# A change to a kernel

A Trainium2 kernel in Tile for eight cores. Each change is traced through the code before it is run; then its result is given, and at the end why.

## The inputs

From the reference program:

~~~python
kernel_name = 'mk_adaln_ffn_d1_seqx_r8_1d7a0b'
~~~

The reference program's inputs, by name, type and shape, before any split over the cores:

~~~text
x: bfloat16 [8, 128, 256]
cond_2048: bfloat16 [8, 256]
L0_cond_Wq: bfloat16 [128, 128]
L0_cond_Wo: bfloat16 [128, 128]
L0_ffn_gate_w: bfloat16 [32, 256]
L0_ffn_w1: bfloat16 [32, 256, 176]
L0_ffn_w2: bfloat16 [32, 176, 256]
L0_ffn_w3: bfloat16 [32, 256, 176]
L0_ffn_sw1: bfloat16 [256, 352]
L0_ffn_sw2: bfloat16 [352, 256]
L0_ffn_sw3: bfloat16 [256, 352]
~~~

## The kernel

This version passes the check below.

~~~python
from contextlib import ExitStack
import ml_dtypes
import numpy as np
from concourse import bass, mybir
from concourse.libnrt import (
    PhysicalAddress,
    get_dma_mask_from_physical,
    logical_to_physical_core_id,
)
BF = mybir.dt.bfloat16
F32 = mybir.dt.float32
ACT = mybir.ActivationFunctionType
ALU = mybir.AluOpType
AX = mybir.AxisListType
POOL = mybir.EngineType.Pool
NEG = -1e30
SAFE = 240.0
def input_shard_spec():
    m = ("core_a", "core_b", "hbm")
    return {
        "x": (m, None, None),
        "cond_2048": (m, None),
        "L0_ffn_w1": ("hbm", None, None),
        "L0_ffn_w3": ("hbm", None, None),
        "L0_ffn_w2": (("core_b", "hbm"), None, None),
    }
def _phys(lg, node):
    return logical_to_physical_core_id(lg, node & 1, trn_type="TRN2")
def _sync(tc, a, b):
    tc.add_manual_dep(
        a.ins,
        b.ins.name,
        mybir.DependencyInfo(mybir.DependencyClass.Sync, mybir.DependencyReason.DATA),
        reason="order of loads",
    )
def kernel(tc, ins, outs):
    nc = tc.nc
    out = outs[0]
    x, cond = ins["x"], ins["cond_2048"]
    Wq, Wo = ins["L0_cond_Wq"], ins["L0_cond_Wo"]
    gw = ins["L0_ffn_gate_w"]
    w1, w2, w3 = ins["L0_ffn_w1"], ins["L0_ffn_w2"], ins["L0_ffn_w3"]
    sw1, sw2, sw3 = ins["L0_ffn_sw1"], ins["L0_ffn_sw2"], ins["L0_ffn_sw3"]
    lt = np.repeat(np.tril(np.ones((8, 8)), -1), 128, axis=1).astype(ml_dtypes.bfloat16)
    lt_d = nc.inline_tensor(lt, name="lt_d")
    with ExitStack() as st:
        cp = st.enter_context(tc.sbuf_pool(name="cp", bufs=1))
        wp = st.enter_context(tc.sbuf_pool(name="wp", bufs=1))
        wk = st.enter_context(tc.sbuf_pool(name="wk", bufs=3))
        pp = st.enter_context(tc.psum_pool(name="pp", bufs=1))
        def ring(shape, dt, name):
            return pp.tile(shape, dt, tag="r", name=name, bufs=6)
        x_sb = cp.tile([128, 256], BF, name="x_sb")
        wq_sb = cp.tile([128, 128], BF, name="wq_sb")
        wo_sb = cp.tile([128, 128], BF, name="wo_sb")
        mcol = cp.tile([128, 2], BF, name="mcol")
        mrow = cp.tile([1, 256], BF, name="mrow")
        gw_sb = cp.tile([32, 256], BF, name="gw_sb")
        lt_sb = cp.tile([1, 8, 128], BF, name="lt_sb")
        warm = cp.tile([1, 2], F32, name="warm")
        nc.sync.dma_start(out=wq_sb[:], in_=Wq[:, :])
        nc.sync.dma_start(out=x_sb[:], in_=x[0])
        nc.sync.dma_start(out=wo_sb[:], in_=Wo[:, :])
        ident = cp.tile([128, 128], BF, name="ident")
        tri = cp.tile([128, 128], BF, name="tri")
        ones = cp.tile([128, 128], BF, name="ones")
        wqT = cp.tile([128, 8, 32], BF, name="wqT")
        th = cp.tile([128, 32], F32, name="th")
        wqc = cp.tile([128, 128], BF, name="wqc")
        v_sb = cp.tile([128, 2, 8, 17], BF, name="v_sb")
        s1 = wp.tile([128, 2, 352], BF, name="s1")
        s3 = wp.tile([128, 2, 352], BF, name="s3")
        s2 = wp.tile([128, 3, 256], BF, name="s2")
        W1 = [wp.tile([128, 2, 8, 176], BF, name=f"w1_{b}") for b in range(4)]
        W3 = [wp.tile([128, 2, 8, 176], BF, name=f"w3_{b}") for b in range(4)]
        W2 = [wp.tile([128, 11, 256], BF, name=f"w2_{b}") for b in range(4)]
        S2 = wp.tile([128, 11, 256], BF, name="S2")
        ST = [wp.tile([128, 2, 2, 2, 2, 176], BF, name=f"st{b}") for b in range(4)]
        every = cp.tile([1, 8, 32], BF, name="every")
        yall = [cp.tile([128, 4, 256], BF, name=f"yall{g}") for g in range(2)]
        for g in range(2):
            nc.vector.memset(yall[g][:], 0.0)
        nc.gpsimd.memset(ones[:], 1.0)
        nc.gpsimd.dma_start(out=mcol[:], in_=cond[0].rearrange("(p j) -> p j", j=2))
        nc.gpsimd.affine_select(
            out=ident[:], in_=ones[:], pattern=[[-1, 128]], compare_op=ALU.is_equal,
            fill=0.0, base=0, channel_multiplier=1,
        )
        nc.gpsimd.dma_start(out=mrow[:], in_=cond[:, :])
        nc.gpsimd.dma_start(out=gw_sb[:], in_=gw[:, :])
        cc = st.enter_context(
            tc.collective(
                replica_groups=[list(range(8))],
                shared_outs=[every[:], yall[0][:], yall[1][:]] + [t[:] for t in W1 + W3 + W2],
                sems=16,
            )
        )
        landed = {}
        def load(key, out_, in_):
            d = nc.sync.dma_start(out=out_, in_=in_)
            done = list(landed.values())
            if len(done) >= 4:
                _sync(tc, d, done[-4])
            landed[key] = d
        def stage(b):
            for k, w in enumerate((w1, w3)):
                for q in range(2):
                    e0 = 8 * q + 2 * b
                    load(
                        (b, k, q),
                        ST[b][:, k, q],
                        w[e0 : e0 + 2].rearrange("e (p j) i -> p e (j i)", j=2),
                    )
        w2v = w2.rearrange("e i d -> (e i) d").rearrange("(p m) d -> p m d", m=11)
        stage(0)
        load("s1", s1[:], sw1[:, :].rearrange("(p j) i -> p j i", j=2))
        load("s3", s3[:], sw3[:, :].rearrange("(p j) i -> p j i", j=2))
        load("d0", S2[0:64], w2v[0:64])
        stage(1)
        stage(2)
        load("s2a", s2[:, 0:2], sw2[0:256].rearrange("(m p) d -> p m d", p=128))
        load("s2b", s2[0:96, 2], sw2[256:352])
        load("d1", S2[64:128], w2v[64:128])
        stage(3)
        cs, ls, ys = cc.sems[0], cc.sems[1], cc.sems[2:4]
        ws, vs = (cc.sems[4:8], cc.sems[8:12]), cc.sems[12:16]
        def to(arm, q):
            r = arm.logical % 8
            p = PhysicalAddress.from_phys(_phys(arm.logical - r + q, arm.node_id_4))
            return dict(rid=p.rid, pnc=p.pnc)
        def share(seq):
            for arm in tc.SwitchCoreId([POOL], n=256):
                r = arm.logical % 8
                z, q4 = r & 1, r & 3
                for kind, b in seq:
                    if kind == "d":
                        pieces = [
                            (
                                [bass.Src(S2[32 * b : 32 * b + 32])],
                                [
                                    bass.Dst(
                                        W2[b][32 * q4 : 32 * q4 + 32],
                                        write_sem=vs[b].sem,
                                        **to(arm, c),
                                    )
                                    for c in (r, r ^ 1, r ^ 2, r ^ 3)
                                ],
                            )
                        ]
                    else:
                        pieces = [
                            (
                                [bass.Src(ST[b][:, kind, q, e, j])],
                                [
                                    bass.Dst(
                                        (W1, W3)[kind][b][:, j, 4 * z + 2 * q + e],
                                        write_sem=ws[kind][b].sem,
                                        **to(arm, c),
                                    )
                                    for c in (r, r ^ 1)
                                ],
                            )
                            for q in range(2)
                            for e in range(2)
                            for j in range(2)
                        ]
                    cc.remote_dma_fused(
                        [bass.RemoteDMATransfer(pieces=pieces, dma_engine_mask=0xFFFF)],
                        local_sem=ls,
                    )
            for kind, b in seq:
                if kind == "d":
                    cc.wait_inc(vs[b], 64, acquire=[W2[b][:]])
                else:
                    cc.wait_inc(ws[kind][b], 32, acquire=[(W1, W3)[kind][b][:]])
        share([(0, 0)])
        share([(1, 0)])
        pid = nc.gpsimd.partition_id()
        nc.gpsimd.dma_start(
            out=lt_sb[:], in_=lt_d[bass.ds(pid, 1), :].rearrange("o (r p) -> o r p", p=128)
        )
        nc.gpsimd.affine_select(
            out=tri[:], in_=ones[:], pattern=[[1, 128]], compare_op=ALU.is_gt,
            fill=0.0, base=0, channel_multiplier=-1,
        )
        share([("d", 0), ("d", 1)])
        share([(0, 1)])
        share([(1, 1)])
        st.enter_context(
            tc.manual_schedule(
                engines={mybir.EngineType.PE, mybir.EngineType.Activation, mybir.EngineType.DVE}
            )
        )
        nc.vector.memset(warm[:], 0.0)
        nc.scalar.activation(warm[:], warm[:], ACT.Exp)
        nc.vector.memset(wqT[:], 0.0)
        def idle(n):
            for _ in range(n):
                nc.tensor.matmul(dm[:], lhsT=ones[:], rhs=ones[:], start=True, stop=True)
        qT = [cp.tile([128, 2, 128], BF, name=f"qT{u}") for u in range(2)]
        ctxT = cp.tile([128, 2, 128], BF, name="ctxT")
        cT = cp.tile([128, 2, 128], BF, name="cT")
        PA = cp.tile([128, 4, 2, 2, 128], BF, name="PA")
        PB = cp.tile([128, 4, 2, 128], BF, name="PB")
        PC = cp.tile([128, 4, 2, 128], BF, name="PC")
        woT = cp.tile([128, 128], BF, name="woT")
        gwT = cp.tile([128, 2, 32], BF, name="gwT")
        rec = cp.tile([128, 2, 8], F32, name="rec")
        ctxn = cp.tile([128, 2, 8, 16], BF, name="ctxn")
        nmrow = cp.tile([1, 256], BF, name="nmrow")
        xs = cp.tile([128, 1], F32, name="xs")
        xsb = cp.tile([128, 1], BF, name="xsb")
        sq = cp.tile([128, 16, 16], F32, name="sq")
        sqh = cp.tile([128, 16], F32, name="sqh")
        sqm = cp.tile([128, 1], BF, name="sqm")
        big = cp.tile([1, 1], F32, name="big")
        flag = cp.tile([1, 1], mybir.dt.int32, name="flag")
        vmc = cp.tile([128, 1], BF, name="vmc")
        vw = cp.tile([1, 128], BF, name="vw")
        def small(shape, dt, name, tag="m"):
            return pp.tile(shape, dt, tag=tag, name=name)
        dm = small([128, 128], F32, "dm", "c")
        idle(17)
        tp = ring([128, 128], BF, "tp")
        nc.tensor.transpose(tp[:], wq_sb[:], ident[:])
        nc.vector.tensor_copy(wqT[:, :, 0:16], tp[:].rearrange("p (h c) -> p h c", c=16))
        nc.scalar.copy(wqc[:], tp[:])
        idle(4)
        for u in range(2):
            t = ring([128, 256], F32, "qp")
            nc.tensor.matmul(
                t[:],
                lhsT=wqT[:, 4 * u : 4 * u + 4, :].rearrange("p h c -> p (h c)"),
                rhs=x_sb[:].rearrange("d (p j) -> d j p", j=2),
                start=True,
                stop=True,
            )
            eng = nc.scalar.copy if u == 0 else nc.vector.tensor_copy
            eng(qT[u][:].rearrange("p j q -> p (j q)"), t[:])
        vp = ring([128, 2, 8, 16], F32, "vp")
        for t in range(2):
            nc.tensor.matmul(vp[:, t], lhsT=x_sb[:, t::2], rhs=wqc[:], start=True, stop=True)
        nc.scalar.activation(sq[:], vp[:].rearrange("p t h c -> p (t h) c"), ACT.Square)
        wop = small([128, 128], BF, "wop")
        nc.tensor.transpose(wop[:], wo_sb[:], ident[:])
        nc.scalar.copy(woT[:], wop[:])
        sA = [ring([128, 2, 256], F32, "sA") for _ in range(4)]
        for u in range(2):
            for i in range(4):
                nc.tensor.matmul(
                    sA[i][:, u],
                    lhsT=qT[u][32 * i : 32 * i + 32, 0],
                    rhs=qT[u][32 * i : 32 * i + 32].rearrange("p j q -> p (j q)"),
                    start=True,
                    stop=True,
                )
        idle(5)
        for i in range(4):
            nc.scalar.activation(
                PA[:, i].rearrange("p u j q -> p u (j q)"), sA[i][:], ACT.Exp, scale=0.25
            )
        nc.vector.tensor_reduce(sqh[:], sq[:], AX.X, ALU.add)
        nc.vector.tensor_reduce(sqm[:], sqh[:], AX.X, ALU.max)
        sqp = small([1, 128], F32, "sqp")
        nc.tensor.matmul(sqp[:], lhsT=sqm[:], rhs=ident[:], start=True, stop=True)
        for t in range(2):
            nc.vector.tensor_scalar(
                v_sb[:, t, :, 0:16], vp[:, t], mcol[:, t : t + 1], None, ALU.mult
            )
        nc.vector.tensor_reduce(big[:], sqp[:], AX.X, ALU.max)
        for t in range(2):
            nc.vector.tensor_scalar(
                v_sb[:, t, :, 16:17],
                mcol[:, t : t + 1].unsqueeze(1).broadcast_to([128, 8, 1]),
                1e-37,
                None,
                ALU.max,
            )
        nc.vector.tensor_scalar(flag[:], big[:], SAFE, None, ALU.is_gt)
        nc.vector.tensor_reduce(xs[:], x_sb[:], AX.X, ALU.add)
        nc.vector.tensor_scalar(nmrow[:], mrow[:], -1.0, 1.0, ALU.mult, ALU.add)
        nc.vector.tensor_scalar_mul(xsb[:], xs[:], 1.0 / 256.0)
        sB = [ring([128, 2, 128], F32, "sB") for _ in range(4)]
        def scores_b(ii):
            for u in range(2):
                for i in ii:
                    nc.tensor.matmul(
                        sB[i][:, u],
                        lhsT=qT[u][32 * i : 32 * i + 32, 1],
                        rhs=qT[u][32 * i : 32 * i + 32, 1],
                        start=True,
                        stop=True,
                    )
        def flip(pc, ii):
            for k, i in enumerate(ii):
                for u in range(2):
                    nc.tensor.transpose(pc[:, k, u], PA[:, i, u, 1], ident[:])
        def unload(pc, ii):
            n = len(ii)
            nc.vector.tensor_copy(PC[:, ii[0] : ii[0] + n], pc[:, 0:n])
        scores_b([0, 1])
        idle(4)
        pc0 = small([128, 2, 2, 128], BF, "pc0")
        flip(pc0, [0, 1])
        unload(pc0, [0, 1])
        vmp = ring([128, 1], F32, "vmp")
        pc2 = ring([128, 1, 2, 128], BF, "pc2")
        flip(pc2, [2])
        nc.tensor.matmul(vmp[:], lhsT=wqc[:], rhs=xsb[:], start=True, stop=True)
        nc.vector.tensor_copy(vmc[:], vmp[:])
        scores_b([2, 3])
        for i in range(4):
            nc.scalar.activation(PB[:, i], sB[i][:], ACT.Exp, scale=0.25)
        idle(5)
        pc3 = ring([128, 1, 2, 128], BF, "pc3")
        flip(pc3, [3])
        vwp = ring([1, 128], F32, "vwp")
        nc.tensor.matmul(vwp[:], lhsT=vmc[:], rhs=woT[:], start=True, stop=True)
        idle(5)
        unsafe = nc.values_load(
            flag[:],
            engines=(
                mybir.EngineType.PE,
                mybir.EngineType.Activation,
                mybir.EngineType.DVE,
            ),
            skip_runtime_bounds_check_because="the flag is only compared with zero",
        )
        unload(pc2, [2])
        unload(pc3, [3])
        with tc.If(unsafe):
            negm = cp.tile([1, 2, 128], BF, name="negm")
            fb = cp.tile([128, 2, 128], F32, name="fb")
            fl = cp.tile([128, 2, 128], F32, name="fl")
            fm = cp.tile([128, 1], F32, name="fm")
            fp = cp.tile([128, 2, 128], BF, name="fp")
            nc.vector.tensor_scalar(
                negm[:], mrow[:].rearrange("o (p j) -> o j p", j=2), -4 * NEG, 4 * NEG,
                ALU.mult, ALU.add,
            )
            fbp = small([128, 2, 128], F32, "fbp")
            nc.tensor.matmul(fbp[:], lhsT=ones[0:1, :], rhs=negm[:], start=True, stop=True)
            nc.vector.tensor_copy(fb[:], fbp[:])
            for j in range(2):
                for i in range(4):
                    for u in range(2):
                        fs = small([128, 2, 128], F32, "fs")
                        nc.tensor.matmul(
                            fs[:],
                            lhsT=qT[u][32 * i : 32 * i + 32, j],
                            rhs=qT[u][32 * i : 32 * i + 32],
                            start=True,
                            stop=True,
                        )
                        nc.vector.tensor_add(fl[:], fs[:], fb[:])
                        nc.vector.tensor_reduce(fm[:], fl[:], AX.XY, ALU.max)
                        nc.vector.tensor_scalar_mul(fm[:], fm[:], -0.25)
                        nc.scalar.activation(fp[:], fl[:], ACT.Exp, bias=fm[:], scale=0.25)
                        ft = small([128, 2, 128], BF, "ft")
                        for kt in range(2):
                            nc.tensor.transpose(ft[:, kt], fp[:, kt], ident[:])
                        last = PC if j == 0 else PB
                        nc.vector.tensor_copy(PA[:, i, u, j], ft[:, 0])
                        nc.vector.tensor_copy(last[:, i, u], ft[:, 1])
        nc.vector.tensor_copy(vw[:], vwp[:])
        cps = [ring([128, 8, 32], F32, "cps0"), ring([128, 8, 32], F32, "cps1")]
        def context(j):
            for i in range(4):
                for u in range(2):
                    h = 4 * u + i
                    last = PC if j == 0 else PB
                    for kt, l in enumerate((PA[:, i, u, j], last[:, i, u])):
                        nc.tensor.matmul(
                            cps[j][:, h, 0:17],
                            lhsT=l,
                            rhs=v_sb[:, kt, h],
                            start=kt == 0,
                            stop=kt == 1,
                        )
        def normalize(j):
            nc.vector.reciprocal(rec[:, j], cps[j][:, :, 16])
            nc.vector.scalar_tensor_tensor(
                ctxn[:, j],
                cps[j][:, :, 0:16],
                mcol[:, j : j + 1],
                rec[:, j].unsqueeze(2).broadcast_to([128, 8, 16]),
                ALU.mult,
                ALU.mult,
            )
        def turn(j, copy):
            ctp = ring([128, 128], BF, "ctp")
            nc.tensor.transpose(ctp[:], ctxn[:, j].rearrange("p h c -> p (h c)"), ident[:])
            copy(ctxT[:, j], ctp[:])
        def project(j, copy):
            nc.tensor.matmul(
                cps_[j][:], lhsT=ctxT[:, j], rhs=woT[:], start=False, stop=True
            )
            copy(cT[:, j], cps_[j][:])
        nc.scalar.activation(warm[:], warm[:], ACT.Silu)
        context(0)
        normalize(0)
        context(1)
        gwp = ring([128, 2, 32], BF, "gwp")
        for j in range(2):
            nc.tensor.transpose(gwp[:, j], gw_sb[:, j::2], ident[0:32, 0:32])
        cps_ = [ring([128, 128], F32, f"cp{j}") for j in range(2)]
        for j in range(2):
            nc.tensor.matmul(
                cps_[j][:], lhsT=nmrow[:, j::2], rhs=vw[:], start=True, stop=False
            )
        turn(0, nc.scalar.copy)
        idle(3)
        normalize(1)
        nc.vector.tensor_copy(gwT[:], gwp[:])
        turn(1, nc.scalar.copy)
        project(0, nc.vector.tensor_copy)
        idle(2)
        project(1, nc.scalar.copy)
        groups = [(-1, [0, 1, 2])]
        for b in range(4):
            groups += [(b, [0, 1, 2, 3]), (b, [4, 5, 6, 7]), (b, [8, 9, 10])]
        H = {}
        def lhs_of(gi, w, m, j):
            b = groups[gi][0]
            if b < 0:
                nn = 96 if m == 2 else 128
                return (s1, s3)[w][:, j, 128 * m : 128 * m + nn], nn
            return (W1, W3)[w][b][:, j].rearrange("p e i -> p (e i)")[:, m::11], 128
        def up(gi, js, w):
            b, ms = groups[gi]
            if (gi, w) not in H:
                H[gi, w] = ring([128, 4, 128], F32, "hp")
            hp = H[gi, w]
            for j in js:
                for k, m in enumerate(ms):
                    lhs, nn = lhs_of(gi, w, m, j)
                    nc.tensor.matmul(
                        hp[0:nn, k],
                        lhsT=lhs,
                        rhs=cT[:, j],
                        start=j == 0 and k == 0,
                        stop=j == 1,
                        skip_group_check=True,
                    )
        HH = {}
        def act(gi):
            b, ms = groups[gi]
            n = len(ms)
            h1, h3 = H[gi, 0], H[gi, 1]
            sg = wk.tile([128, 4, 128], BF, tag="sg", name="sg")
            hh = wk.tile([128, 4, 128], BF, tag="hh", name="hh", bufs=13)
            cuts = [(slice(0, 128), slice(0, n))]
            if b < 0:
                cuts = [(slice(0, 128), slice(0, 2)), (slice(0, 96), slice(2, 3))]
            for sl, kk in cuts:
                nc.scalar.activation(sg[sl, kk], h1[sl, kk], ACT.Silu)
                nc.vector.tensor_mul(hh[sl, kk], sg[sl, kk], h3[sl, kk])
            HH[gi] = hh
        def gated(gi):
            b, ms = groups[gi]
            n = len(ms)
            h1, h3 = H[gi, 0], H[gi, 1]
            sg = wk.tile([128, 4, 128], BF, tag="sg", name="sg")
            hh = wk.tile([128, 4, 128], BF, tag="hh", name="hh", bufs=13)
            nc.scalar.activation(sg[:, :n], h1[:, :n], ACT.Silu)
            nc.vector.tensor_mul(
                hh[:, :n], h3[:, :n], G[:, b].unsqueeze(1).broadcast_to([128, n, 128])
            )
            nc.vector.tensor_mul(hh[:, :n], hh[:, :n], sg[:, :n])
            HH[gi] = hh
        top = cp.tile([128, 8], F32, name="top")
        rep = cp.tile([128, 32], F32, name="rep")
        ex = cp.tile([128, 32], F32, name="ex")
        es_ = cp.tile([128, 1], F32, name="es_")
        mask = cp.tile([128, 32], BF, name="mask")
        cnt = cp.tile([1, 32], BF, name="cnt")
        gate = cp.tile([128, 32], BF, name="gate")
        keep = cp.tile([128, 32], F32, name="keep")
        G = cp.tile([128, 4, 128], BF, name="G")
        gexp = cp.tile([128, 4, 8, 16], BF, name="gexp")
        mine = cp.tile([128, 256], BF, name="mine")
        up(0, [0], 0)
        up(0, [0], 1)
        rl = small([128, 32], F32, "rl")
        for j in range(2):
            nc.tensor.matmul(rl[:], lhsT=cT[:, j], rhs=gwT[:, j], start=j == 0, stop=j == 1)
        up(0, [1], 0)
        up(0, [1], 1)
        up(1, [0], 0)
        nc.vector.max(out=top[:], in_=rl[:])
        nc.vector.tensor_scalar(th[:], rl[:], top[:, 0:1], 0.5, ALU.subtract, ALU.mult)
        nc.scalar.activation(th[:], th[:], ACT.Tanh)
        nc.vector.memset(top[:, 6:8], 3e38)
        nc.vector.match_replace(
            out=rep[:], in_to_replace=top[:], in_values=rl[:], imm_value=-3e38
        )
        nc.vector.tensor_tensor(mask[:], rep[:], rl[:], ALU.not_equal)
        ct_ps = small([1, 32], F32, "ct_ps")
        up(1, [1], 0)
        up(1, [0], 1)
        nc.tensor.matmul(ct_ps[:], lhsT=ones[:, 0:1], rhs=mask[:], start=True, stop=True)
        nc.vector.tensor_copy(cnt[:], ct_ps[:])
        up(1, [1], 1)
        inc = cc.remote_dma_broadcast_einops(
            every[:], cnt[:], remote_sem=cs, repeat="R p f -> S p R f", local_sem=ls
        )
        cc.wait_inc(cs, inc, acquire=[every[:]])
        share([(0, 2)])
        share([(1, 2)])
        share([("d", 2), ("d", 3)])
        share([(0, 3)])
        share([(1, 3)])
        for w in (0, 1):
            up(2, [0, 1], w)
        act(0)
        for w in (0, 1):
            up(3, [0, 1], w)
        act(1)
        nc.vector.tensor_scalar(rep[:], th[:], -1.0, 1.0, ALU.mult, ALU.add)
        nc.vector.reciprocal(rep[:], rep[:])
        nc.vector.scalar_tensor_tensor(ex[:], th[:], 1.0, rep[:], ALU.add, ALU.mult)
        nc.vector.tensor_reduce(es_[:], ex[:], AX.X, ALU.add)
        nc.vector.reciprocal(es_[:], es_[:])
        for w in (0, 1):
            up(4, [0, 1], w)
        act(2)
        def weigh(gi):
            b, ms = groups[gi]
            n = len(ms)
            hh = HH[gi]
            if b >= 0:
                nc.vector.tensor_mul(
                    hh[:, :n], hh[:, :n], G[:, b].unsqueeze(1).broadcast_to([128, n, 128])
                )
        yps = [None, None]
        def deliver(cols, last):
            for arm in tc.SwitchCoreId([POOL], n=256):
                r = arm.logical % 8
                dst = _phys(arm.logical - r, arm.node_id_4)
                p = PhysicalAddress.from_phys(dst)
                cc.remote_dma(
                    yall[r // 4][:, r % 4, cols],
                    mine[:, cols],
                    remote_sem=ys[r // 4],
                    pid=p.pnc,
                    routing_id=p.rid,
                    dma_engine_mask=get_dma_mask_from_physical(arm.pa.phys, dst),
                )
                if r == 0 and last:
                    for g in range(2):
                        tot = 0
                        for q in range(4 * g, 4 * g + 4):
                            ps = _phys(arm.logical + q, arm.node_id_4)
                            tot += bin(get_dma_mask_from_physical(ps, dst)).count("1")
                        cc.wait_inc(ys[g], 2 * tot, acquire=[yall[g][:]])
        def begin(half, tag):
            yps[half] = small([128, 128], F32, f"yp{half}", tag)
            nc.tensor.matmul(
                yps[half][:],
                lhsT=ident[:],
                rhs=x_sb[:, 128 * half : 128 * half + 128],
                start=True,
                stop=False,
            )
        def down(gi, half):
            b, ms = groups[gi]
            hh, n = HH[gi], len(ms)
            for k, m in enumerate(ms):
                if b < 0:
                    nn = 96 if m == 2 else 128
                    l, r = hh[0:nn, k], s2[0:nn, m]
                else:
                    l, r = hh[:, k], W2[b][:, m]
                nc.tensor.matmul(
                    yps[half][:],
                    lhsT=l,
                    rhs=r[:, 128 * half : 128 * half + 128],
                    start=False,
                    stop=gi == len(groups) - 1 and k == n - 1,
                )
        ps_ = small([128, 32], F32, "ps_")
        nc.tensor.matmul(ps_[:], lhsT=tri[:], rhs=mask[:], start=True, stop=False)
        act(3)
        for r in range(8):
            nc.tensor.matmul(
                ps_[:], lhsT=lt_sb[:, r], rhs=every[:, r], start=False, stop=r == 7
            )
        for w in (0, 1):
            up(5, [0, 1], w)
        nc.vector.scalar_tensor_tensor(keep[:], ps_[:], 256.0, mask[:], ALU.is_lt, ALU.mult)
        nc.vector.scalar_tensor_tensor(gate[:], ex[:], es_[:], keep[:], ALU.mult, ALU.mult)
        for e in range(2):
            nc.vector.tensor_copy(
                gexp[:, :, e::2],
                gate[:]
                .rearrange("p (q b e) -> p b q e", b=4, e=2)[:, :, :, e : e + 1]
                .broadcast_to([128, 4, 4, 16]),
            )
        act(4)
        up(6, [0, 1], 0)
        gps = small([128, 4, 128], F32, "gps")
        for b in range(4):
            nc.tensor.matmul(
                gps[:, b],
                lhsT=gexp[:, b].rearrange("p e i -> p (e i)"),
                rhs=ident[:],
                start=True,
                stop=True,
            )
        act(5)
        up(6, [0, 1], 1)
        nc.scalar.copy(G[:], gps[:])
        weigh(1)
        begin(0, "c")
        down(0, 0)
        weigh(2)
        act(6)
        up(7, [0, 1], 0)
        up(7, [0, 1], 1)
        begin(1, "m")
        down(0, 1)
        weigh(3)
        weigh(4)
        for half in range(2):
            down(1, half)
        for half in range(2):
            down(2, half)
        gated(7)
        for half in range(2):
            down(3, half)
        weigh(5)
        for half in range(2):
            down(4, half)
        for gi in (8, 9):
            up(gi, [0, 1], 1)
            up(gi, [0, 1], 0)
            if gi == 8:
                weigh(6)
            gated(gi)
            for half in range(2):
                down(gi - 3, half)
        for gi in (10, 11, 12):
            up(gi, [0, 1], 1)
            up(gi, [0, 1], 0)
            gated(gi)
            if gi == 10:
                for half in range(2):
                    down(7, half)
        for half, gis in ((0, (8, 9, 10, 11)), (1, (8, 9)), (0, (12,)), (1, (10, 11, 12))):
            for gi in gis:
                down(gi, half)
        ov = out.rearrange("r p f -> p r f")
        for half in range(2):
            cols = slice(128 * half, 128 * half + 128)
            nc.scalar.copy(mine[:, cols], yps[half][:])
            deliver(cols, half == 1)
        nc.scalar.dma_start(out=ov[:, 0], in_=mine[:])
        nc.sync.dma_start(out=ov[:, 1:4], in_=yall[0][:, 1:4])
        nc.scalar.dma_start(out=ov[:, 4:8], in_=yall[1][:])
        cc.wait_inc(
            ls,
            192 + nc.gpsimd.remote_dma_broadcast_local_sem_inc,
            acquire_for_writing=[S2[:], cnt[:]] + [t[:] for t in ST],
            block_collective=True,
        )
~~~

## The check

Each version is built for the chip and then run in the instruction-level simulator with its race detector on. The run must end, and the outputs must be finite and agree with the reference within bounds. A version can fail by a data race, a semaphore race, a deadlock, NaN or inf, wrong values, a read of memory that it has not written, or a refusal by the build. The simulator fills memory that was never written with NaN and refuses most reads of bytes that still belong to an earlier tile. Tile gives a tile its slot at its first write; tiles of one tag take their slots in the order in which the code first writes them, while other ready work may be reordered; a deadlock over slots is found when the kernel is built.

## Change 1, to the kernel above

~~~diff
--- before.py
+++ after.py
@@ -538,13 +538,15 @@
                 r = arm.logical % 8
                 dst = _phys(arm.logical - r, arm.node_id_4)
                 p = PhysicalAddress.from_phys(dst)
+                mask = get_dma_mask_from_physical(arm.pa.phys, dst)
                 cc.remote_dma(
                     yall[r // 4][:, r % 4, cols],
                     mine[:, cols],
                     remote_sem=ys[r // 4],
                     pid=p.pnc,
                     routing_id=p.rid,
-                    dma_engine_mask=get_dma_mask_from_physical(arm.pa.phys, dst),
+                    dma_engine_mask=mask,
+                    local_sem=ls,
                 )
                 if r == 0 and last:
                     for g in range(2):
@@ -553,6 +555,15 @@
                             ps = _phys(arm.logical + q, arm.node_id_4)
                             tot += bin(get_dma_mask_from_physical(ps, dst)).count("1")
                         cc.wait_inc(ys[g], 2 * tot, acquire=[yall[g][:]])
+                if last:
+                    cc.wait_inc(
+                        ls,
+                        192
+                        + nc.gpsimd.remote_dma_broadcast_local_sem_inc
+                        + 2 * bin(mask).count("1"),
+                        acquire_for_writing=[S2[:], cnt[:], mine[:]] + [t[:] for t in ST],
+                        block_collective=True,
+                    )
         def begin(half, tag):
             yps[half] = small([128, 128], F32, f"yp{half}", tag)
             nc.tensor.matmul(
@@ -657,9 +668,3 @@
         nc.scalar.dma_start(out=ov[:, 0], in_=mine[:])
         nc.sync.dma_start(out=ov[:, 1:4], in_=yall[0][:, 1:4])
         nc.scalar.dma_start(out=ov[:, 4:8], in_=yall[1][:])
-        cc.wait_inc(
-            ls,
-            192 + nc.gpsimd.remote_dma_broadcast_local_sem_inc,
-            acquire_for_writing=[S2[:], cnt[:]] + [t[:] for t in ST],
-            block_collective=True,
-        )
~~~

### Trace

1. The diff, in order.
 - Hunk 1, in `deliver`: a Python name `mask` is bound per arm to `get_dma_mask_from_physical(arm.pa.phys, dst)`. It is passed as `dma_engine_mask`, and `local_sem=ls` is added to the `cc.remote_dma` that reads `mine[:, cols]`. `ls` is `cc.sems[1]`.
 - Hunk 2, in `deliver`: when `last`, every arm runs `cc.wait_inc(ls, 192 + bcast + 2 * popcount(mask))`. It acquires `S2`, `cnt`, `mine` and the four `ST` tiles for writing, with `block_collective=True`.
 - Hunk 3: the old final wait on `ls`, after the output DMAs, is removed. No tile, tag, bank or shape changes.

2. Name `mask`. The kernel already has `mask = cp.tile([128, 32], BF, name="mask")`, read by `ct_ps`, `ps_` and `keep`. Does the new assignment overwrite it? `deliver` is a nested function without `nonlocal`, so its `mask` is local. `deliver` reads no tile called `mask`, and the local is bound at the top of each arm, before both uses. The routing mask is the same value as before.

3. Count on `ls` before the deliveries. The `share` calls are (0,0); (1,0); d0 and d1; (0,1); (1,1); then (0,2); (1,2); d2 and d3; (0,3); (1,3). That makes 8 weight transfers and 4 down transfers, so 12 calls of `remote_dma_fused`, each with `dma_engine_mask=0xFFFF` and `local_sem=ls`. 12 x 16 = 192, the printed constant. The broadcast of `cnt` adds `remote_dma_broadcast_local_sem_inc`. The removed wait used exactly this sum.

4. New increments. `deliver(cols, False)` runs for half 0 and `deliver(cols, True)` for half 1, so each core issues two `remote_dma` with the same source tile, destination tile and mask. What does one add to `ls`? The receiving side shows the scale: `tot` sums popcounts over four senders, and the root waits `2 * tot` for two halves, so one delivery adds one per engine in the mask remotely. The fused transfers give 16 locally for 16 mask bits, the same rule on the local side. The Trainium skill's DMA page says the completion semaphore counts participating engines, each posting +1 after its data. On that rule two deliveries add 2 x popcount, matching the new term. If a mask has 16 bits the target is 192 + bcast + 32; if 4 bits, 192 + bcast + 8. The builder's local increment for a plain `remote_dma` is not printed, so this rests on the two visible analogies.

5. Can a wrong set of increments meet the wait? The target equals the sum of every increment ever aimed at `ls` on that core: 12 fused, 1 broadcast, 2 deliveries. No subset reaches it, so reaching it means everything landed. There is still only one wait on `ls` per executed path, and it follows both deliveries. Had the old wait stayed with the old total, delivery increments could have filled in for an unfinished transfer; hunk 3 removes it.

6. Does every increment come before the wait in issue? Pool is not in `manual_schedule`, so Tile may reorder it. The wait sits in the arm after the second `remote_dma`, and that send reads `mine[:, 128:256]`, written by `nc.scalar.copy` from `yps[1]`. That accumulator needs the weights of all four batches, acquired by the waits after every `share`, and `G`, which depends on `every` and thus on the broadcast. The acquire of `S2`, `ST` and `cnt` also follows the sends reading them. The first delivery's half precedes in the code.

7. Deadlock across cores. Arm r = 0 first waits on `ys[0]` and `ys[1]`, then on `ls`. Ranks 1 to 7 wait on `ls` only, which their own transfers raise without needing an action by rank 0 after its `ys` wait. Rank 0's own delivery is issued ahead of both waits. In the last arm on rank 0: two sends issued, `ys` waits met by all eight senders, `ls` met by local completions. No cycle appears.

8. Could per-arm waits add up while building? `SwitchCoreId` emits arms in turn, and if `wait_inc` kept one running Python total, arm 1 would wait for a doubled value and hang. The passing code has `wait_inc(ys[g], ...)` only for r = 0, so in an eight-core run it exercises a single arm and does not settle this. The treatment of per-arm waits and of `block_collective=True` inside an arm is not printed. Nothing printed shows accumulation; the existing wait shows only that an acquire inside an arm builds. This remains a residual risk.

9. Effect of acquiring `mine` for writing. Afterwards `nc.scalar.dma_start(out=ov[:, 0], in_=mine[:])` reads `mine`. Is the data still there? No instruction writes `mine` after the copies; the acquire only orders accesses. The output DMA may now wait for Pool, which waits for sends already in flight. ACT has only its output DMAs after this, so no Pool wait depends on them. Concurrent reading by sends and the output DMA would be harmless in any case.

10. Removed block and its companions. The former wait kept `S2`, `ST` and `cnt` from reuse before the sends ended; the moved one acquires the same tiles plus `mine`. The last writes to `ST` and `S2` are the staged loads, long before. The three output DMAs touch none of them, and `yall` is still acquired on rank 0 ahead of the reads. On other ranks `yall` holds the zeros from `memset`, as before.

11. Legality and space. The additions are semaphore waits and increments on Pool with SBUF sources; no PSUM operand reaches GpSimd or a DMA. No bytes are added.

12. Weighing. The riskiest access is the acquire of `mine` with the new per-arm total. It closes on `2 * bin(mask).count("1")`, matched against two deliveries with the same mask. The open point is builder treatment of a blocking wait inside core arms, where a hang would be the likely form. The printed lines show no fault, so the forecast is that the check passes.

Verdict before the run: it passes the check (chance of passing: 69 in 100).

### Result

The version passed the check.

## Why change 1 passed

A near version failed with a semaphore race:

~~~text
concourse.bass_interp.WorkerRaceCondition: Worker process crashed during simulation: 5 (exit code 1), 6 (exit code 1), 7 (exit code 1), 8 (exit code 1)
Worker 5 raised bass_rust.SemaphoreRace: Pool (I-5873) waits for semaphore $102 collective_1_88 >= 8, which can be met by Pool (I-182) (incremented it to 16) and also by Pool (I-4113) (incremented it to 216): on hardware the wait may pass after either.
(The other workers' errors are in this exception's `raised`, and on stderr.)
~~~

From that version to this one:

~~~diff
--- before.py
+++ after.py
@@ -549,7 +549,4 @@
                     local_sem=ls,
                 )
-                cc.wait_inc(
-                    ls, bin(mask).count("1"), acquire_for_writing=[mine[:, cols]]
-                )
                 if r == 0 and last:
                     for g in range(2):
@@ -559,4 +556,13 @@
                             tot += bin(get_dma_mask_from_physical(ps, dst)).count("1")
                         cc.wait_inc(ys[g], 2 * tot, acquire=[yall[g][:]])
+                if last:
+                    cc.wait_inc(
+                        ls,
+                        192
+                        + nc.gpsimd.remote_dma_broadcast_local_sem_inc
+                        + 2 * bin(mask).count("1"),
+                        acquire_for_writing=[S2[:], cnt[:], mine[:]] + [t[:] for t in ST],
+                        block_collective=True,
+                    )
         def begin(half, tag):
             yps[half] = small([128, 128], F32, f"yp{half}", tag)
@@ -663,8 +669,2 @@
         nc.sync.dma_start(out=ov[:, 1:4], in_=yall[0][:, 1:4])
         nc.scalar.dma_start(out=ov[:, 4:8], in_=yall[1][:])
-        cc.wait_inc(
-            ls,
-            192 + nc.gpsimd.remote_dma_broadcast_local_sem_inc,
-            acquire_for_writing=[S2[:], cnt[:]] + [t[:] for t in ST],
-            block_collective=True,
-        )
~~~

The easiest place to break is the count on `ls`. That one semaphore collects 12 `remote_dma_fused` sends (12 x 16 = 192), the `cnt` broadcast and two deliveries, and nothing orders their completions. Only the full sum identifies what has landed. The line that keeps this right is `+ 2 * bin(mask).count("1")`, added to `192` and the broadcast term. One total then covers every increment aimed at `ls`, so no subset meets it. The Trainium skill's DMA page gives the same rule for in-flight DMAs sharing a semaphore: one can fill another's count.

The near version declared `cc.wait_inc(ls, bin(mask).count("1"), ...)` after each send. Its message shows a Pool wait for `>= 8`, met by I-182, which raised the semaphore to 16, and by I-4113, which raised it to 216. I-182 is likely the first fused send and I-4113 likely a delivery: 192 + 16 + 8 = 216, if the broadcast adds 16. The second delivery would then bring that core's own increments to 224. A wait for 8 therefore proves nothing about `mine`.

With `block_collective=True` the single wait runs on Pool after both deliveries of its core, which two calls of `deliver` issue. Each arm announces its own total, so masks that differ between cores do no harm.

On a chip. No chip run of this version is shown, and a pass in the simulator leaves that open.

The trace in hindsight. Step 5 decided it: the target equals the sum of all increments, so no subset reaches it.

Step 7 is false in "Arm r = 0 first waits on `ys[0]` and `ys[1]`": those calls declare counts and delay this core's later reads and writes of `yall`; of these waits only the `ls` wait runs on Pool.

Step 9 is false in "The output DMA may now wait for Pool": `acquire_for_writing` delays later writes only, and that DMA reads `mine`.

The tools' rule settles step 8's doubt, since arms may announce different totals. Step 4's local increment per engine rested on analogy; the pass supports it, and so does the 216 in the message if it is 192 + 16 + 8. The 8 there is only the count that the near version declared. The count of 12 in step 3 holds.

To carry over. When sends are added to a semaphore that other transfers already raise, check that the wait's count is the sum of every increment aimed at it on that core, except those ordered after the wait or after the increments that it counts; a count for the new sends alone can be met by the older ones.
